# A change to a kernel

A Trainium2 kernel in raw Bass. Each change is traced through the code before it is run; then its result is given, and at the end why.

## The inputs

The reference program's inputs, by name, type and shape:

~~~text
x: float32 [4096, 128]
adj: float32 [4096, 4096]
L0_gnn_W1: float32 [128, 128]
L0_gnn_b1: float32 [128]
L0_gnn_W2: float32 [128, 128]
L0_gnn_b2: float32 [128]
L1_gnn_ff0_w: float32 [2, 128, 128]
L1_gnn_ff1_w: float32 [2, 128, 128]
L1_gnn_attn_w: float32 [2, 256]
L1_gnn_g1: float32 [128]
L1_gnn_b1: float32 [128]
L1_gnn_g2: float32 [128]
L1_gnn_b2: float32 [128]
~~~

## The kernel

This version passes the check below. Parts that the changes do not touch are left out, as marked.

~~~python
import math
from contextlib import ExitStack
import concourse.bass as bass
from concourse import mybir
F32 = mybir.dt.float32
BF16 = mybir.dt.bfloat16
U8 = mybir.dt.uint8
I32 = mybir.dt.int32
ALU = mybir.AluOpType
ACT = mybir.ActivationFunctionType
AX_X = mybir.AxisListType.X
P = 128
GW = 512
BPG = GW // P
WIDE = 1024
JB = 2
RING = 4
SLOPE = 0.01
WINDOW = 48.0
LN_EPS = 1e-5
# ... lines 21 to 30 left out
def at_turn(count):
    if isinstance(count, Count):
        assert count.start >= 0, count.start
        return count.turn * count.step + count.start
    return count
def bcast(column, n):
    return column.unsqueeze(2).broadcast_to([column.shape[0], column.shape[1], n])
def build(nc, t, out):
    N, C = t["adj"].shape[0], t["W1"].shape[0]
    K = (t["weights"].shape[1] - C - 6) // (3 * C + 2)
    B = N // P
# ... lines 42 to 45 left out
    G = N // WIDE
    GB = WIDE // P
    NC = B // JB
# ... lines 49 to 54 left out
    with ctx:
        block_scope = ctx
        def sb(name, shape, dtype, scope=None):
            return (scope or block_scope).enter_context(nc.sbuf_tensor(name, shape, dtype))
        def sem(name):
            return block_scope.enter_context(nc.semaphore(name))
        W = sb("W", [P, 4, B, C], F32)
# ... lines 62 to 68 left out
        Z0, X1, Z1, ACC = range(4)
# ... lines 70 to 75 left out
        mixed = sb("mixed", [P, K, 2 * C + 1], F32)
# ... lines 77 to 81 left out
        half = sb("half", [P, B], F32)
# ... lines 83 to 97 left out
        early_st = sb("early_st", [P, GB], F32)
        early_rows = sb("early_rows", [GB, P], F32)
# ... lines 100 to 114 left out
        factor = sb("factor", [P, B], F32)
        capped = sb("capped", [P, GB], F32)
        log_part = sb("log_part", [P, GB], F32)
        has_sum = sb("has_sum", [P, GB], F32)
        drop = sb("drop", [P, GB], F32)
        fdrop = sb("fdrop", [P, GB], F32)
        inv = sb("inv", [P, GB], F32)
        sumsq = sb("sumsq", [P, GB], F32)
        rs = sb("rs", [P, GB], F32)
        fin_bn = sb("fin_bn", [P, GB, 6], F32)
        fin_mv = sb("fin_mv", [P, GB, 2], F32)
        fin_scale = sb("fin_scale", [P, GB], F32)
        fin_shift = sb("fin_shift", [P, GB], F32)
# ... lines 128 to 133 stand in the diff
        colacc = xT0
        raw_sums = xT0
        dinv_row = W[:, X1, :, :].rearrange("p b c -> p (b c)")
        rowbuf = W[:, Z1:ACC + 1, :, :].rearrange("p u b c -> p u (b c)")
        first = ExitStack()
# ... lines 139 to 155 left out
        A = sb("A", [P, B, 2 * C + 1], F32)
        numS = sb("numS", [P, WIDE], F32)
        mix = sb("mix", [P, GB, 2, C], F32)
        squares = sb("squares", [P, GB, C], F32)
        final = sb("final", [P, GB, C], F32)
        ps = ctx.enter_context(nc.psum_tensor("ps", [P, 8, GW], F32))
        def sems(names):
            return [sem(name) for name in names.split()]
        x_loaded = [sem(f"x_loaded{k}") for k in range(XP)]
        first_loaded, consts, skip_loaded, ident_ready, zeros_ready, skip_step, skip_ready = sems(
            "first_loaded consts skip_loaded ident_ready zeros_ready skip_step skip_ready")
        row_loaded = sems("row_loaded0 row_loaded1")
        half_loaded = sems("half_loaded0 half_loaded1")
        col_loaded = [sem(f"col_loaded{s}") for s in range(RING)]
        mask_stored = sems("mask_stored0 mask_stored1")
        mask_loaded = [sem(f"mask_loaded{s}") for s in range(TS)]
        xw_done, xw_ready, rowsum_done, deg_step, deg_ready, root_ready = sems(
            "xw_done xw_ready rowsum_done deg_step deg_ready root_ready")
        stat_ready, diag_ready, dinv_ready, pe_block, agg_done, h_summed, hT_ready, hw_done, g_ready, g_copied, mask_made, tile_step = sems(
            "stat_ready diag_ready dinv_ready pe_block agg_done h_summed hT_ready hw_done g_ready g_copied mask_made tile_step")
        own_ready, colown_done, colacc_done, colrow_ready, colpart_step = sems(
            "own_ready colown_done colacc_done colrow_ready colpart_step")
        weights_done, weights_read, gain_mix_ready, mix_step, products_ready, consts_ready, centred = sems(
            "weights_done weights_read gain_mix_ready mix_step products_ready consts_ready centred")
        raw_ready, tr_done, rows_ready, stats_ready, moments_ready, scale_ready, r2_ready, pool_step = sems(
            "raw_ready tr_done rows_ready stats_ready moments_ready scale_ready r2_ready pool_step")
        x1_ready, st_done, st_step, st_ready, s_turned, s_copied, s_stored = sems(
            "x1_ready st_done st_step st_ready s_turned s_copied s_stored")
        z_moved, early_step, early_ready, early_turned, early_copied, early_stored = sems(
            "z_moved early_step early_ready early_turned early_copied early_stored")
        span_turned, top_step, top_done = sems("span_turned top_step top_done")
        mix_turned, mixT_ready, mix_done, mix_ready, z_done, z_read = sems(
            "mix_turned mixT_ready mix_done mix_ready z_done z_read")
        span_step, span_ready, npass_step, npass_ready = sems("span_step span_ready npass_step npass_ready")
        gref_step, below_ready, inside_step, exp_ready, weigh_step, yw_ready = sems(
            "gref_step below_ready inside_step exp_ready weigh_step yw_ready")
        row_in, row_capped, row_ready, relu_made, t_made, chunk_done = sems(
            "row_in row_capped row_ready relu_made t_made chunk_done")
        ref_step, drop_ready, factor_ready, kept = sems("ref_step drop_ready factor_ready kept")
        num_copied, fold_done, fold_read, inv_ready, att_made, squared, rs_step, rs_ready = sems(
            "num_copied fold_done fold_read inv_ready att_made squared rs_step rs_ready")
        y_scaled, y_ready, exp_y_ready, part_summed, sum_ready = sems(
            "y_scaled y_ready exp_y_ready part_summed sum_ready")
# ... lines 199 to 206 stand in the diff
        def block_of(tensor, b):
            return tensor[:, bass.ds(b, 1), :].rearrange("p o n -> p (o n)")
        def row_of(tensor, g):
            return tensor[:, bass.ds(g * GW, GW)]
        def bank(g):
# ... lines 212 to 214 left out
        def group(k):
            return slice(k * BPG, (k + 1) * BPG)
        def cols(k, n=P):
            return slice(k * n, (k + 1) * n)
# ... lines 219 to 235 left out
        PHASE = NC
# ... lines 237 to 246 left out
        def blocks_of(k, part=None):
            lo = k * GB + (0 if part is None else part * BPG)
            return slice(lo, lo + (GB if part is None else BPG))
        def half_of(part):
            return slice(part * BPG, (part + 1) * BPG)
        def mixed_half(part, which):
            return mix[:, half_of(part), bass.ds(which, 1), :].rearrange("p b o c -> p b (o c)")
# ... lines 254 to 259 stand in the diff
        block = ctx.enter_context(nc.Block())
        @block.sync
        def _(sp):
            for k in range(XP):
                sp.dma_start(xT0[:, cols(k, N // XP)], t["xT"][:, cols(k, N // XP)]).then_inc(x_loaded[k], 16)
            for b in range(B):
                u = b % RING
                sp.wait_ge(rowsum_done, b + 1)
                for lo, hi in row_parts(b):
                    sp.dma_start(rowbuf[:, b % 2, lo:hi], adj_rows[b, :, lo:hi])\
                        .then_inc((row_loaded if hi == N else half_loaded)[b % 2], 16)
                sp.wait_ge(pe_block, b + 1)
                if b >= RING:
                    sp.wait_ge(colacc_done, b - RING + 1)
                sp.dma_start(colbuf[:, u, :], adj_cols[b, :, :]).then_inc(col_loaded[u], 16)
                if b == WEIGHTS_AT:
                    sp.dma_start(weights[:, 0:t["weights"].shape[1]], t["weights"]).then_inc(consts, 16)
            sp.wait_ge(colacc_done, B - 2)
            for u in range(AHEAD):
                sp.wait_ge(rowsum_done, B + ROW_CREDIT)
                sp.dma_start(rowbuf[:, u, :], dram_block(adj_cols, u)).then_inc(row_loaded[u], 16)
            sp.wait_ge(colrow_ready, B - 1)
            sp.dma_start(raw_sums, t["xT"]).then_inc(skip_loaded, 16)
            def reload(u, b, turn):
                sp.wait_ge(pe_block, turn + (1 + MASK_CREDIT))
                sp.wait_ge(mask_made, turn + (1 + MASK_CREDIT))
                sp.dma_start(colbuf[:, u, :], dram_block(adj_cols, b)).then_inc(col_loaded[u], 16)
            for u in range(RING):
                reload(u, AHEAD + u, u)
            for n in range(AHEAD):
                sp.wait_ge(pe_block, RING + n + (1 + MASK_CREDIT))
                sp.wait_ge(mask_made, RING + n + (1 + MASK_CREDIT))
                sp.dma_start(late(n)[0], dram_block(adj_cols, late(n)[1])).then_inc(row_loaded[n], 16)
            with sp.Fori(1, ROUNDS) as i:
# ... lines 294 to 297 left out
            def source_row(h, g):
                sp.dma_start(Rrow[:, g % 2, :], s_dram[bass.ds(h, 1), cols(g, WIDE)].rearrange("o n -> (o n)").partition_broadcast(P))\
                    .then_inc(row_in, 16)
            def store(f, k):
                sp.wait_ge(out_ready, at_turn(f + 1))
                sp.dma_start(out_v[:, blocks_of(k), :], final[:, :, :]).then_inc(stored, 16)
            def phase(q, g, next_h, f):
                for c in range(NC):
                    sp.wait_ge(t_made, at_turn(q * (G * NC) + (g * NC + c + 1)))
                    sp.dma_start(mring[:, c % TS, :, :],
                                 mask_dram[cols(c, JB), :, cols(g, WIDE)].rearrange("b p n -> p b n"))\
                        .then_inc(mask_loaded[c % TS], 16)
                    if c == 6:
                        if isinstance(q, int) and g == 0:
                            sp.wait_ge(s_stored, 16)
                        else:
                            sp.wait_ge(relu_made, at_turn(q * (G * NC) + g * NC))
                        source_row(next_h, (g + 1) % G)
                    if c == NC - 1 and f is not None:
                        store(f, (g - 2) % G)
            for n in range(LATE):
                turn = B - LATE + n
                sp.wait_ge(mask_made, turn + (1 + MASK_CREDIT))
                sp.dma_start(dram_block(mask_dram, late(n)[1]), mtile[:, turn % SN, :]).then_inc(mask_stored[turn % SN], 16)
            sp.wait_ge(early_stored, 16)
            source_row(0, 0)
            sp.wait_ge(agg_done, 2 * NG)
            for s in range(SN):
                sp.wait_ge(mask_stored[s], 16 * (B // SN) + STORE_CREDIT)
            sp.sem_inc(stored, 16)
            n = None
            for g in range(G):
                if g == G - 1:
                    more = more_passes(sp)
                phase(0, g, 0 if g < G - 1 else (more == 0), None)
            with sp.Fori(0, more * 2 + 1) as turn:
                q = Count(turn, 1, 1)
                for g in range(G):
# ... lines 336 to 345 stand in the diff
            pool.memset(ident[:, :], 0.0).then_inc(ident_ready, 1)
            pool.memset(half[:, :], -0.5).then_inc(ident_ready, 1)
            pool.wait_ge(ident_ready, 2)
            pool.affine_select(out=ident[:, :], in_=ident[:, :], compare_op=ALU.not_equal, fill=1.0, base=0,
                               pattern=[[-1, P]], channel_multiplier=1).then_inc(ident_ready, 1)
# ... lines 351 to 355 left out
            pool.memset(mixed[:, :, 2 * C:2 * C + 1], 1.0 / C).then_inc(consts_ready, 1)
            def spread_scale(b):
                pool.wait_ge(diag_ready, b + 1)
                pool.partition_all_reduce(dinv_row[:, cols(b)], diag[:, b % RING, :], P, bass.bass_isa.ReduceOp.add)\
                    .then_inc(dinv_ready, 1)
            for b in range(1, B):
# ... lines 362 to 364 left out
                pool.partition_all_reduce(colrow[:, b % 2, :], colacc[:, cols(b)], P, bass.bass_isa.ReduceOp.add)\
# ... lines 366 to 381 left out
            for k in range(NG):
                own = raw_sums[:, cols(k, GW)]
                pool.tensor_scalar(own, own, b2_col, None, ALU.add).then_inc(skip_step, 1)
                pool.wait_ge(skip_step, k + 1)
                pool.tensor_tensor(own, own, dinv_row[:, cols(k, GW)], ALU.mult).then_inc(skip_ready, 1)
# ... lines 387 to 391 left out
            def scale_rows(k):
                pool.wait_ge(moments_ready, k + 1)
                pstep(pool.tensor_tensor(rstd[:, group(k)], mv[:, group(k), 1], eps_all[:, group(k)], ALU.add))
                pool.tensor_tensor(rstd[:, group(k)], rstd[:, group(k)], half[:, group(k)], ALU.pow).then_inc(scale_ready, 1)
            def scale_again(k, n):
                pool.wait_ge(scale_ready, k + n)
                own = slice(k * BPG, (k + n) * BPG)
                r = r2[:, own]
                pstep(pool.tensor_tensor(r, rstd[:, own], rstd[:, own], ALU.mult))
                pstep(pool.tensor_tensor(r, r, mv[:, own, 1], ALU.mult))
                pstep(pool.tensor_scalar(r, r, LN_EPS, 1.0, ALU.add, ALU.mult))
                pool.tensor_tensor(r, r, half[:, own], ALU.pow).then_inc(r2_ready, n)
# ... lines 404 to 409 left out
            def row_scale(m, part):
                u = m * 2 + part
                pool.wait_ge(squared, at_turn(u + 1))
                pool.sem_inc(pool_gate, 1)
                pool.tensor_scalar(rs[:, half_of(part)], sumsq[:, half_of(part)], 1.0 / C, LN_EPS, ALU.mult, ALU.add)\
                    .then_inc(rs_step, 1)
                pool.wait_ge(rs_step, at_turn(u + 1))
                pool.tensor_tensor(rs[:, half_of(part)], rs[:, half_of(part)], half[:, 0:BPG], ALU.pow).then_inc(rs_ready, 1)
            def final_scale(f):
                pool.wait_ge(fin_moments, at_turn(f + 1))
                pool.sem_inc(pool_gate, 1)
                pool.tensor_scalar(fin_scale[:, :], fin_mv[:, :, 1], LN_EPS, 1.0, ALU.add, ALU.mult).then_inc(fin_step, 1)
                pool.wait_ge(fin_step, at_turn(f + 1))
                pool.tensor_tensor(fin_scale[:, :], fin_scale[:, :], half[:, 0:GB], ALU.pow).then_inc(fin_scaled, 1)
            for g in range(1, G):
                for part in range(2):
                    row_scale(g - 1, part)
            more = more_passes(pool)
            with pool.Fori(0, more * 2 + 1) as turn:
                q = Count(turn, 1, 1)
                for g in range(G):
                    final_scale(q * G + (g - G))
# ... lines 432 to 446 stand in the diff
            act.wait_ge(zeros_ready, 3)
            act.activation(small[:, 10:11], small[:, 9:10], ACT.Sqrt)
            for s in range(SN):
                act.sem_inc(mask_stored[s], STORE_CREDIT)
# ... lines 451 to 453 left out
            for b in range(B):
                parts = row_parts(b)
                for part, (lo, hi) in enumerate(parts):
# ... lines 457 to 466 left out
            for head in range(K):
                at = (1 - head) * C
                act.activation(mixed[:, head, at:at + C], ps[:, 0, cols(head)], ACT.Copy).then_inc(weights_read, 1)
# ... lines 470 to 477 left out
            for turn, (u, b) in enumerate(FIRST_TURNS):
# ... lines 479 to 484 left out
            act.activation(small[:, 11:12], small[:, 8:9], ACT.Exp)
# ... lines 486 to 495 left out
            act.activation(early_rows[:, :], ps[0:GB, 1, 0:P], ACT.Copy).then_inc(early_copied, 1)
# ... lines 497 to 503 left out
            for head in range(K):
                at = head * C
                act.activation(mixed[:, head, at:at + C], ps[:, 1, cols(K + head)], ACT.Copy).then_inc(mix_ready, 1)
# ... lines 507 to 511 left out
            act.dma_start(s_dram.rearrange("k (b p) -> (k b) p", p=P)[GB:K * B, :], s_rows[GB:K * B, :]).then_inc(s_stored, 16)
            def turn_weights(q):
                if not isinstance(q, int):
                    act.wait_ge(relu_made, at_turn(q * (G * NC)))
                act.wait_ge(below_ready, at_turn(q + 1))
                act.activation(ratio[:, :], below[:, :], ACT.Exp, scale=1.0 - SLOPE)
                act.activation(weight[:, :], below[:, :], ACT.Exp, scale=SLOPE).then_inc(exp_ready, 1)
                act.wait_ge(exp_ready, at_turn(q + 1))
            def exp_row(ph, slot):
                act.wait_ge(row_capped, at_turn(ph + 1))
                act.activation(Rrow[:, slot, :], Rrow[:, slot, :], ACT.Exp, scale=1.0 - SLOPE).then_inc(row_ready, 1)
            def relus(q, g, c):
# ... lines 524 to 527 left out
                for j in range(JB):
                    last = act.activation(T[:, c % TS, j, :], Rrow[:, g % 2, :], ACT.Relu,
                                          scale=ratio[:, c * JB + j:c * JB + j + 1], bias=small[:, 8:9])
                last.then_inc(relu_made, 1)
            def exp_factor(q, g):
                act.wait_ge(drop_ready, at_turn(q * G + (g - G + 1)))
                act.activation(factor[:, blocks_of(g)], drop[:, :], ACT.Exp).then_inc(factor_ready, 1)
            def copy_sums(m, k):
                act.wait_ge(chunk_done, at_turn(m * NC + (NC + TS)))
                if not (isinstance(m, int) and m == 0):
                    act.wait_ge(fold_done, at_turn(m * 2))
                lo = (k % 2) * 2
                act.activation(numS[:, :], ps[:, lo:lo + 2, :].rearrange("p a n -> p (a n)"), ACT.Copy).then_inc(num_copied, 2)
            def copy_half(q, part):
                m = q * G + (G - 1)
                if part == 0:
                    act.wait_ge(half_done, at_turn(q + 1))
                    act.wait_ge(fold_done, at_turn(m * 2))
                else:
                    act.wait_ge(chunk_done, at_turn(m * NC + (NC + TS)))
                    act.sem_inc(act_gate, 1)
                act.activation(numS[:, cols(part, GW)], ps[:, (G - 1) % 2 * 2 + part, :], ACT.Copy).then_inc(num_copied, 1)
            def square(m, h, part):
                u = m * 2 + part
                act.wait_ge(att_made, at_turn(u + 1))
                act.sem_inc(act_gate, 1)
                for i in range(part * BPG, (part + 1) * BPG):
                    last = act.activation(squares[:, i, :], mix[:, i, bass.ds(1 - h, 1), :].rearrange("p o c -> p (o c)"),
                                          ACT.Square, accum_out=sumsq[:, i:i + 1])
                last.then_inc(squared, 1)
            def scale_y(m, h, part):
                u = m * 2 + part
                act.wait_ge(rs_ready, at_turn(u + 1))
                act.sem_inc(act_gate, 1)
                for i in range(part * BPG, (part + 1) * BPG):
                    last = act.activation(mix[:, i, bass.ds(1 - h, 1), :].rearrange("p o c -> p (o c)"),
                                          mix[:, i, bass.ds(h, 1), :].rearrange("p o c -> p (o c)"),
                                          ACT.Copy, scale=rs[:, i:i + 1])
                last.then_inc(y_scaled, 1)
            def exp_y(m, h, part):
                u = m * 2 + part
                act.wait_ge(y_ready, at_turn(u + 1))
                act.sem_inc(act_gate, 1)
                act.activation(mixed_half(part, h), mixed_half(part, 1 - h), ACT.Exp, scale=float(K),
                               bias=exp_shift[:, :]).then_inc(exp_y_ready, 1)
            def final_rows(f, k, dst, part):
                if part == 0:
                    act.wait_ge(fin_shifted, at_turn(f + 1))
                    act.wait_ge(stored, at_turn(f * 16 + 16))
                    act.sem_inc(act_gate, 1)
                for i in range(part * BPG, (part + 1) * BPG):
                    last = act.activation(final[:, i, :], W[:, bass.ds(dst, 1), k * GB + i, :].rearrange("p o c -> p (o c)"),
                                          ACT.Identity, scale=fin_scale[:, i:i + 1], bias=fin_shift[:, i:i + 1])
                if part == 1:
                    last.then_inc(out_ready, 1)
            def ending(s, m, h, k, finish, last_pass):
# ... lines 584 to 591 left out
                if s in (14, 18):
                    exp_y(m, h, (s - 14) // 4)
                if s in (25, 26) and finish:
                    final_rows(m - 2, k, ACC - 3 * h, s - 25)
            turn_weights(0)
            exp_row(0, 0)
            for g in range(G):
                for c in range(NC):
# ... lines 600 to 606 stand in the diff
                            ending(c + PHASE * (back - 1), g - back, 0, g - back, False, None)
            copy_half(0, 0)
            more = more_passes(act)
            with act.Fori(0, more * 2 + 1) as turn:
                q = Count(turn, 1, 1)
                turn_weights(q)
                for g in range(G):
                    for c in range(NC):
# ... lines 615 to 621 stand in the diff
                            ending(c + PHASE * (back - 1), q * G + (g - back), h, (g - back) % G, True, q - 1)
# ... lines 623 to 642 stand in the diff
            v.sem_inc(mask_made, MASK_CREDIT)
            v.sem_inc(t_made, TS)
            v.memset(zeros[:, :], 0.0).then_inc(zeros_ready, 1)
            v.memset(small[:, 8:9], -1.0).then_inc(zeros_ready, 1)
            v.memset(small[:, 9:10], 1.0).then_inc(zeros_ready, 1)
            v.memset(exp_shift[:, :], 1.0 - LOG_K).then_inc(zeros_ready, 1)
            v.wait_ge(ident_ready, 4)
            DS = 7
            for b in range(B):
# ... lines 652 to 655 left out
                else:
                    before, own, rest = (b - 1) % RING, cols(b), slice((b + 1) * P, N)
                    if b == 1:
                        v.tensor_copy(colacc[:, own], colbuf[:, before, own]).then_inc(colown_done, 1)
                    else:
                        v.wait_ge(colacc_done, b - 1)
                        v.tensor_tensor(colacc[:, own], colacc[:, own], colbuf[:, before, own], ALU.add).then_inc(colown_done, 1)
# ... lines 663 to 686 left out
                v.reciprocal(small[:, 4:5], small[:, 3:4]).then_inc(deg_step, 1)
# ... lines 688 to 700 left out
                own = colbuf[:, u, cols(b)]
# ... lines 702 to 715 left out
            def add_first_bias(k):
                v.wait_ge(agg_done, k + 1)
                v.wait_ge(dinv_ready, (k + 1) * BPG)
# ... lines 719 to 740 left out
            for head in range(K):
                at = (1 - head) * C
                v.tensor_reduce(row_mean[:, head:head + 1], mixed[:, head, at:at + C], AX_X, ALU.add).then_inc(mix_step, 1)
# ... lines 744 to 750 left out
            def add_self(block, b):
                own = block[:, bass.ds(b * P, P)]
                v.tensor_tensor(own, own, ident[:, :], ALU.add).then_inc(own_ready, 1)
            def make_mask(turn, block, b, tile, stored):
                v.wait_ge(mask_stored[tile], stored)
                v.tensor_scalar(mtile[:, tile, :], block, 0.0, None, ALU.is_gt).then_inc(tile_step, 1)
                v.wait_ge(tile_step, turn + 1)
                own = mtile[:, tile, bass.ds(b * P, P)]
                v.tensor_tensor(own, own, ident_u8[:, :], ALU.max).then_inc(mask_made, 1)
# ... lines 760 to 789 left out
            def add_features(k):
                v.wait_ge(agg_done, NG + k + 1)
                v.wait_ge(skip_ready, k + 1)
                own = raw_sums[:, cols(k, GW)]
                v.tensor_tensor(own, ps[:, k, :], own, ALU.add).then_inc(raw_ready, 1)
# ... lines 795 to 812 left out
            for k in range(NG - 1):
# ... lines 814 to 818 left out
                if k == EARLY - 3:
# ... lines 820 to 822 left out
                    v.tensor_tensor(early_st[:, :], ps[:, 0, 0:2 * K * GB].rearrange("p (b m) -> p m b", m=2 * K)[:, 0, :],
                                    rstd[:, 0:GB], ALU.mult).then_inc(early_step, 1)
                    v.wait_ge(early_step, 1)
                    v.tensor_tensor(early_st[:, :], early_st[:, :], r2[:, 0:GB], ALU.mult).then_inc(early_step, 1)
# ... lines 827 to 873 left out
            def weigh(q, c):
                if not isinstance(q, int):
                    v.wait_ge(chunk_done, at_turn(q * (G * NC) + (c + 1 + TS - NC)))
# ... lines 877 to 880 left out
            def mask(q, g, c):
                at = q * (G * NC) + (g * NC + c)
                v.wait_ge(mask_loaded[c % TS], at_turn(q * (G * NC // TS * 16) + (g * (NC // TS) + c // TS + 1) * 16))
# ... lines 884 to 904 left out
            def reference(q, h, new_head, g, s):
                at = q * (G * 4) + (g * 4 + 2 * G - 4 * G)
                own = ref[:, blocks_of(g)]
# ... lines 908 to 930 left out
            def take_sums(m, k, part, first_pass, bank=4):
                u = m * 2 + part
                v.wait_ge(fold_done, at_turn(u + 1))
                blocks = blocks_of(k, part)
                if first_pass:
                    v.tensor_copy(A[:, blocks, :], ps[:, 4:4 + BPG, 0:2 * C + 1]).then_inc(fold_read, 1)
                else:
                    if part == 0:
                        v.wait_ge(factor_ready, at_turn(m - (G - 2)))
                        v.wait_ge(kept, at_turn(m - (G - 2)))
                    for i, b in enumerate(range(k * GB + part * BPG, k * GB + (part + 1) * BPG)):
                        last = v.scalar_tensor_tensor(out=A[:, b, :], in0=ps[:, bank + i, 0:2 * C + 1], scalar=factor[:, b:b + 1],
                                                      in1=A[:, b, :], op0=ALU.mult, op1=ALU.add)
                    last.then_inc(fold_read, 1)
            def mix_rows(m, h, k, part):
                u = m * 2 + part
                v.wait_ge(fold_read, at_turn(u + 1))
                v.reciprocal(inv[:, half_of(part)], A[:, blocks_of(k, part), 2 * C]).then_inc(inv_ready, 1)
                v.wait_ge(inv_ready, at_turn(u + 1))
                v.sem_inc(dve_gate, 1)
# ... lines 951 to 956 left out
            def add_bias(m, h, part):
                u = m * 2 + part
                v.wait_ge(y_scaled, at_turn(u + 1))
                v.sem_inc(dve_gate, 1)
                y = mixed_half(part, 1 - h)
                v.tensor_tensor(y, y, head_slice(y_bias, h).unsqueeze(1).broadcast_to([P, BPG, C]), ALU.add).then_inc(y_ready, 1)
            def elu(m, h, k, part, stage):
                u = m * 2 + part
                blocks = blocks_of(k, part)
                total = plane(ACC - 3 * h, blocks)
                if stage == 0:
                    v.wait_ge(y_ready, at_turn(u + 1))
                    v.sem_inc(dve_gate, 1)
                    v.scalar_tensor_tensor(out=total, in0=mixed_half(part, 1 - h), scalar=-1.0 / K,
                                           in1=plane(X1 + 2 * h, blocks), op0=ALU.max, op1=ALU.add).then_inc(part_summed, 1)
                else:
                    v.wait_ge(exp_y_ready, at_turn(u + 1))
                    v.wait_ge(part_summed, at_turn(u + 1))
                    v.sem_inc(dve_gate, 1)
                    v.scalar_tensor_tensor(out=total, in0=mixed_half(part, h), scalar=1.0 / K,
                                           in1=total, op0=ALU.min, op1=ALU.add).then_inc(sum_ready, 1)
            def final_stats(m, h, k, part):
                f = m - 2
                v.wait_ge(sum_ready, at_turn(m * 2 + part + 1))
                v.sem_inc(dve_gate, 1)
                for i in range(part * BPG, (part + 1) * BPG):
                    last = v.bn_stats(fin_bn[:, i, :], W[:, bass.ds(ACC - 3 * h, 1), k * GB + i, :].rearrange("p o c -> p (o c)"))
                last.then_inc(fin_stats, 1)
            def final_moments(f):
                v.wait_ge(fin_stats, at_turn(f * 2 + 2))
                v.sem_inc(dve_gate, 1)
# ... lines 988 to 1027 left out
            for r in range(Z_FIRST, Z_FIRST + Z_MOVED):
                v.wait_ge(z_done, r + 1)
                for i in range(2):
                    b = 2 * r + i
                    last = v.tensor_scalar(W[:, Z0:Z1 + 1:2, b, :],
                                           ps[:, 2 + r % Z_BANKS, cols(i, 2 * C)].rearrange("p (h c) -> p h c", h=K),
                                           rstd[:, b:b + 1], None, ALU.mult)
                last.then_inc(z_moved, 1)
            for g in range(G):
                if g == G - 1:
                    more = more_passes(v)
                for c in range(NC):
                    mask(0, g, c)
                    if g == 0:
                        if c + 1 < NC:
# ... lines 1043 to 1057 left out
                    if g == 2 and c == 5:
                        v.memset(A[:, blocks_of(G - 1), :], 0.0).then_inc(kept, 1)
                        v.memset(factor[:, blocks_of(G - 1)], 1.0).then_inc(factor_ready, 1)
# ... lines 1061 to 1063 left out
                    if g == G - 1:
                        if c == 9:
                            v.tensor_copy(gref[:, CUR:CUR + 1], gref[:, bass.ds(more == 0, 1)]).then_inc(gref_step, 1)
                        if c == 10:
                            v.wait_ge(gref_step, 3)
# ... lines 1069 to 1075 stand in the diff
            with v.Fori(0, more * 2 + 1) as turn:
                q = Count(turn, 1, 1)
                weigh_weights(q)
                weigh(q, 0)
                for g in range(G):
                    for c in range(NC):
                        mask(q, g, c)
                        if g == 0 and c + 1 < NC:
# ... lines 1084 to 1088 left out
                        if g == G - 1:
                            if c == 9:
                                v.tensor_copy(gref[:, CUR:CUR + 1], gref[:, bass.ds(turn + 1 == more, 1)]).then_inc(gref_step, 1)
                            if c == 10:
                                v.wait_ge(gref_step, at_turn(q * 2 + 3))
# ... lines 1094 to 1160 stand in the diff
                return pe.matmul(*args, skip_group_check=True, **kw)
            def zero_banks(start, stop, k):
                return multiply(ps[:, k, :], zeros[:, 0:P], zeros[:, :], start=start, stop=stop)
            def aggregate(u, blocks):
                for k in range(NG):
                    last = multiply(ps[:, k, :], stat[:, u, :], blocks[:, u, cols(k, GW)], start=False, stop=False)
                return last
            def times_w2(k):
                pe.wait_ge(hT_ready, k + 1)
                for ib in range(BPG):
                    last = multiply(ps[:, k, cols(ib)], hT[:, k % HB, cols(ib)], w2[:, :], start=True, stop=True)
                last.then_inc(hw_done, 1)
            pe.sem_inc(pe_block, COL_CREDIT)
            pe.sem_inc(chunk_done, TS)
            pe.wait_ge(first_loaded, 16)
            for k in range(NG):
                pe.wait_ge(x_loaded[k * XP // NG], 16)
                for b in range(k * BPG, (k + 1) * BPG):
                    last = multiply(ps[:, k, cols(b % BPG)], xT0[:, cols(b)], w1[:, :], start=True, stop=True)
# ... lines 1180 to 1196 left out
            for i in range(NG + SN):
                k = i
                if k < NG:
                    last = multiply(ps[:, k, :], stat[:, u, :], colbuf[:, u, cols(k, GW)], start=False, stop=k < NG - 1)
                    last.then_inc(agg_done if k < NG - 1 else pe_block, 1)
                if k == NG - 1:
                    multiply(ps[:, k, 0:2], zeros[:, 0:P], zeros[:, 0:2], start=False, stop=True).then_inc(agg_done, 1)
# ... lines 1204 to 1273 left out
            for k in range(2, NG):
# ... lines 1275 to 1281 left out
                if k == EARLY:
                    pe.wait_ge(x1_ready, 2)
                    pe.transpose(ps[0:GB, 1, 0:P], early_st[:, :], ident[:, :]).then_inc(early_turned, 1)
# ... lines 1285 to 1310 left out
            multiply(ps[:, 7, 0:2 * K], ones[0:2 * K, :], top_diag[:, :], start=True, stop=True).then_inc(top_done, 1)
# ... lines 1312 to 1315 left out
            def chunk(q, g, c):
                pe.wait_ge(t_made, at_turn(q * (G * NC) + (g * NC + c + TS + 1)))
                if g == 0:
                    pe.wait_ge(yw_ready, at_turn(q * NC + (c + 1)))
# ... lines 1320 to 1330 left out
            def chunk_half(q, g, c, part):
                if part == 0:
                    pe.wait_ge(t_made, at_turn(q * (G * NC) + (g * NC + c + TS + 1)))
# ... lines 1334 to 1338 left out
                elif c == NC - 1:
                    last.then_inc(half_done, 1)
            def fold_sums(m, h, part):
                u = m * 2 + part
                pe.wait_ge(num_copied, at_turn(u + 1))
                if not (isinstance(u, int) and u == 0):
                    pe.wait_ge(fold_read, at_turn(u))
                for ib in range(BPG):
                    last = multiply(ps[:, 4 + ib, 0:2 * C + 1], numS[:, cols(part * BPG + ib)],
                                    mixed[:, bass.ds(h, 1), :].rearrange("p o c -> p (o c)"), start=True, stop=True)
                last.then_inc(fold_done, 1)
# ... lines 1350 to 1352 left out
            def halves(q, h):
                for c in range(SPLIT, NC):
# ... lines 1355 to 1357 left out
            for g in range(G):
                for c in range(NC):
# ... lines 1360 to 1369 left out
            with pe.Fori(0, more * 2 + 1) as turn:
                q = Count(turn, 1, 1)
                for g in range(G):
                    for c in range(NC):
                        if g == G - 1 and c >= SPLIT:
                            chunk_half(q, g, c, 0)
                        else:
                            chunk(q, g, c)
                        ending(c, q * G + (g - 1), (turn >= more) if g >= 1 else (turn > more), g >= 1)
                halves(q, turn >= more)
# ... lines 1380 to 1387 stand in the diff
    import numpy as np
    from concourse import bacc
    from concourse.bass_utils import run_bass_kernel_spmd
    ff0, ff1, attn = np.asarray(L1_gnn_ff0_w), np.asarray(L1_gnn_ff1_w), np.asarray(L1_gnn_attn_w)
    heads, c = ff0.shape[0], ff0.shape[1]
# ... lines 1393 to 1406 left out
~~~

## The check

Each version is built for the chip and then run in the instruction-level simulator with its race detector on. The run must end, and the outputs must be finite and agree with the reference within bounds. A version can fail by a data race, a semaphore race, a deadlock, NaN or inf, wrong values, a read of memory that it has not written, or a refusal by the build. The simulator fills memory that was never written with NaN and refuses most reads of bytes that still belong to an earlier tile. The race detector takes semaphore waits and drains, with what follows from them, as order. Queue order serves between TensorE's matmuls and transposes, except in the row-tile case below; on another engine it does not order a compute instruction's write after an earlier compute instruction's read, whatever the distance. It also counts as data races, when nothing orders them, two engines on one PSUM bank and 32-partition quadrant, reads included; two matmuls from different row tiles of one tiling mode into one bank and quadrant; and two Pool instructions in which different Q7 cores both read or both write the same 16 partitions, the cores being counted from each operand's start partition. A wait on an engine's compute instruction covers its earlier compute instructions. Most reads of SBUF or PSUM bytes last written under another tensor's name are refused, padding included.

## Change 1, to the kernel above

~~~diff
--- before.py
+++ after.py
@@ -128,6 +128,7 @@
         tail_bn = sb("tail_bn", [P, GB, 6], F32)
         tail_mv = sb("tail_mv", [P, GB, 2], F32)
         tail_scale = sb("tail_scale", [P, GB], F32)
+        tail_shift = sb("tail_shift", [P, BPG], F32)
         exp_shift = sb("exp_shift", [P, 1], F32)
         x1 = W[:, X1, :, :]
         xT0 = W[:, Z0, :, :].rearrange("p b c -> p (b c)")
@@ -199,8 +200,8 @@
         fin_stats, fin_moments, fin_step, fin_scaled, fin_shifted, out_ready, stored = sems(
             "fin_stats fin_moments fin_step fin_scaled fin_shifted out_ready stored")
         act_gate, dve_gate, pool_gate, sp_gate = sems("act_gate dve_gate pool_gate sp_gate")
-        half_done, tail_mixed, tail_stats, tail_moments, tail_step, tail_scaled, tail_ready = sems(
-            "half_done tail_mixed tail_stats tail_moments tail_step tail_scaled tail_ready")
+        half_done, tail_mixed, tail_stats, tail_moments, tail_step, tail_scaled, tail_shifted, tail_written, tail_ready = sems(
+            "half_done tail_mixed tail_stats tail_moments tail_step tail_scaled tail_shifted tail_written tail_ready")
         adj_rows = t["adj"].rearrange("(b p) n -> b p n", p=P)
         adj_cols = t["adjT"].rearrange("(b p) n -> b p n", p=P)
         out_v = out.rearrange("(b p) c -> p b c", p=P)
@@ -254,6 +255,7 @@
         tail_rows = numS[:, :].rearrange("p (b c) -> p b c", c=C)
         SPLIT = NC - TS
         LOG_K = math.log(K)
+        PIECES = [slice(0, BPG), slice(BPG, BPG + 2), slice(BPG + 2, GB)]
         TAIL_BANK = 0
         def plane(which, blocks):
             return W[:, bass.ds(which, 1), blocks, :].rearrange("p o b c -> p (o b) c")
@@ -336,10 +338,10 @@
                     phase(q, g, (turn >= more) if g < G - 1 else (turn + 1 >= more), q * G + (g - G))
             last_phase = Count(more, 2 * G, 2 * G - 1)
             store(last_phase - 3, G - 2)
-            for part in range(2):
-                sp.wait_ge(tail_ready, part + 1)
-                sp.dma_start(out_v[:, blocks_of(G - 1, part), :], tail_rows[:, half_of(part), :]).then_inc(stored, 16)
-            sp.wait_ge(stored, at_turn((last_phase + 1) * 16))
+            for n, own in enumerate(PIECES):
+                sp.wait_ge(*((tail_written, 1) if n == 0 else (tail_ready, n)))
+                sp.dma_start(out_v[:, (G - 1) * GB + own.start:(G - 1) * GB + own.stop, :], tail_rows[:, own, :]).then_inc(stored, 16)
+            sp.wait_ge(stored, at_turn((last_phase + 2) * 16))
             sp.sem_inc(sp_gate, 1)
         @block.gpsimd
         def _(pool):
@@ -432,15 +434,22 @@
                     for part in range(2):
                         row_scale(q * G + (g - 1), part)
             last_phase = Count(more, 2 * G, 2 * G - 1)
-            row_scale(last_phase, 0)
+            def tail_row_scale(n):
+                own = PIECES[n]
+                pool.wait_ge(squared, at_turn(last_phase * 2 + (n + 1)))
+                pool.sem_inc(pool_gate, 1)
+                pool.tensor_scalar(rs[:, own], sumsq[:, own], 1.0 / C, LN_EPS, ALU.mult, ALU.add).then_inc(rs_step, 1)
+                pool.wait_ge(rs_step, at_turn(last_phase * 2 + (n + 1)))
+                pool.tensor_tensor(rs[:, own], rs[:, own], half[:, own], ALU.pow).then_inc(rs_ready, 1)
+            tail_row_scale(0)
             final_scale(last_phase - 3)
-            row_scale(last_phase, 1)
-            for part in range(2):
-                own = tail_scale[:, half_of(part)]
-                pool.wait_ge(tail_moments, part + 1)
-                pool.tensor_scalar(own, tail_mv[:, half_of(part), 1], LN_EPS, 1.0, ALU.add, ALU.mult).then_inc(tail_step, 1)
-                pool.wait_ge(tail_step, part + 1)
-                pool.tensor_tensor(own, own, half[:, 0:BPG], ALU.pow).then_inc(tail_scaled, 1)
+            tail_row_scale(1)
+            tail_row_scale(2)
+            for n, own in enumerate(PIECES):
+                pool.wait_ge(tail_moments, n + 1)
+                pool.tensor_scalar(tail_scale[:, own], tail_mv[:, own, 1], LN_EPS, 1.0, ALU.add, ALU.mult).then_inc(tail_step, 1)
+                pool.wait_ge(tail_step, n + 1)
+                pool.tensor_tensor(tail_scale[:, own], tail_scale[:, own], half[:, own], ALU.pow).then_inc(tail_scaled, 1)
         @block.scalar
         def _(act):
             act.dma_start(w1[:, :], t["W1"]).then_inc(first_loaded, 16)
@@ -600,7 +609,7 @@
                     relus(0, g, c)
                     if g == 0 and TS <= c + 1 < TS + ZR - Z_WAITING:
                         read_z(Z_WAITING + c + 1 - TS)
-                    if c == 13:
+                    if c == (13 if g < G - 1 else NC - 1):
                         exp_row(g + 1, (g + 1) % 2)
                     for back in (2, 1):
                         if g >= back:
@@ -615,7 +624,7 @@
                         relus(q, g, c)
                         if c == 8:
                             exp_factor(q, g)
-                        if c == 13:
+                        if c == (13 if g < G - 1 else NC - 1):
                             exp_row(q * G + (g + 1), (g + 1) % 2)
                         for back in (2, 1):
                             h = (turn >= more) if g >= back else (turn > more)
@@ -623,20 +632,32 @@
                 copy_half(q, 0)
             last_phase = Count(more, 2 * G, 2 * G - 1)
             previous = last_phase - 1
-            def tail_square(part):
-                for i in range(part * BPG, (part + 1) * BPG):
+            def tail_square(n):
+                for i in range(PIECES[n].start, PIECES[n].stop):
                     act.wait_ge(tail_mixed, i + 1)
                     last = act.activation(squares[:, i, :], mix[:, i, 0, :], ACT.Square, accum_out=sumsq[:, i:i + 1])
                 last.then_inc(squared, 1)
+            def tail_exp(n):
+                act.wait_ge(y_ready, at_turn(last_phase * 2 + (n + 1)))
+                act.sem_inc(act_gate, 1)
+                act.activation(mix[:, PIECES[n], 1, :], mix[:, PIECES[n], 0, :], ACT.Exp, scale=float(K),
+                               bias=exp_shift[:, :]).then_inc(exp_y_ready, 1)
             scale_y(previous, 1, 1)
             exp_y(previous, 1, 1)
             tail_square(0)
             copy_half(Count(more, 2, 1), 1)
-            exp_y(last_phase, 1, 0)
+            tail_exp(0)
             tail_square(1)
+            tail_square(2)
+            tail_exp(1)
             final_rows(previous - 2, G - 2, ACC - 3, 0)
-            exp_y(last_phase, 1, 1)
+            tail_exp(2)
             final_rows(previous - 2, G - 2, ACC - 3, 1)
+            act.wait_ge(tail_shifted, 1)
+            for i in range(BPG):
+                last = act.activation(tail_rows[:, i, :], W[:, Z0, (G - 1) * GB + i, :], ACT.Identity,
+                                      scale=tail_scale[:, i:i + 1], bias=tail_shift[:, i:i + 1])
+            last.then_inc(tail_written, 1)
         @block.vector
         def _(v):
             v.sem_inc(rowsum_done, ROW_CREDIT)
@@ -1069,7 +1090,7 @@
                             set_window(1, more == 0)
                         if c in (10, 11):
                             set_inside(1, more == 0, c - 10)
-                        if c == 12:
+                        if c == NC - 1:
                             cap_row(G, 0)
                     elif c == 12:
                         cap_row(g + 1, (g + 1) % 2)
@@ -1094,67 +1115,100 @@
                                 set_window(q + 1, turn + 1 >= more)
                             if c in (10, 11):
                                 set_inside(q + 1, turn + 1 >= more, c - 10)
-                            if c == 12:
+                            if c == NC - 1:
                                 cap_row(q * G + G, 0)
                         elif c == 12:
                             cap_row(q * G + (g + 1), (g + 1) % 2)
             last_phase = Count(more, 2 * G, 2 * G - 1)
             previous = last_phase - 1
-            def tail_mix(part):
-                v.wait_ge(fold_read, at_turn(last_phase * 2 + part + 1))
-                v.reciprocal(inv[:, half_of(part)], A[:, blocks_of(G - 1, part), 2 * C]).then_inc(inv_ready, 1)
-                v.wait_ge(inv_ready, at_turn(last_phase * 2 + part + 1))
+            def tail_sums(n):
+                own = PIECES[n]
+                for i in range(own.start, own.stop):
+                    b = (G - 1) * GB + i
+                    v.wait_ge(fold_done, at_turn(last_phase * 2 + (2 + i - BPG)))
+                    last = v.scalar_tensor_tensor(out=A[:, b, :], in0=ps[:, TAIL_BANK + i - BPG, 0:2 * C + 1],
+                                                  scalar=factor[:, b:b + 1], in1=A[:, b, :], op0=ALU.mult, op1=ALU.add)
+                last.then_inc(fold_read, 1)
+            def tail_mix(n):
+                own = PIECES[n]
+                v.wait_ge(fold_read, at_turn(last_phase * 2 + (n + 1)))
+                v.reciprocal(inv[:, own], A[:, (G - 1) * GB + own.start:(G - 1) * GB + own.stop, 2 * C]).then_inc(inv_ready, 1)
+                v.wait_ge(inv_ready, at_turn(last_phase * 2 + (n + 1)))
                 v.sem_inc(dve_gate, 1)
-                for i in range(part * BPG, (part + 1) * BPG):
+                for i in range(own.start, own.stop):
                     b = (G - 1) * GB + i
                     v.scalar_tensor_tensor(out=mix[:, i, :, :], in0=A[:, b, 0:2 * C].rearrange("p (o c) -> p o c", o=2),
                                            scalar=inv[:, i:i + 1], in1=W[:, X1:X1 + 2, b, :],
                                            op0=ALU.mult, op1=ALU.add).then_inc(tail_mixed, 1)
-            def tail_y(part):
-                v.wait_ge(rs_ready, at_turn(last_phase * 2 + part + 1))
+            def tail_y(n):
+                v.wait_ge(rs_ready, at_turn(last_phase * 2 + (n + 1)))
                 v.sem_inc(dve_gate, 1)
-                for i in range(part * BPG, (part + 1) * BPG):
+                for i in range(PIECES[n].start, PIECES[n].stop):
                     last = v.scalar_tensor_tensor(out=mix[:, i, 0, :], in0=mix[:, i, 1, :], scalar=rs[:, i:i + 1],
                                                   in1=y_bias[:, 1, :], op0=ALU.mult, op1=ALU.add)
                 last.then_inc(y_ready, 1)
-            def tail_norm(part):
-                v.wait_ge(sum_ready, at_turn(last_phase * 2 + part + 1))
+            def tail_elu(n, stage):
+                own = PIECES[n]
+                blocks = slice((G - 1) * GB + own.start, (G - 1) * GB + own.stop)
+                total = W[:, Z0, blocks, :]
+                if stage == 0:
+                    v.wait_ge(y_ready, at_turn(last_phase * 2 + (n + 1)))
+                    v.sem_inc(dve_gate, 1)
+                    v.scalar_tensor_tensor(out=total, in0=mix[:, own, 0, :], scalar=-1.0 / K, in1=W[:, ACC, blocks, :],
+                                           op0=ALU.max, op1=ALU.add).then_inc(part_summed, 1)
+                else:
+                    v.wait_ge(exp_y_ready, at_turn(last_phase * 2 + (n + 1)))
+                    v.wait_ge(part_summed, at_turn(last_phase * 2 + (n + 1)))
+                    v.sem_inc(dve_gate, 1)
+                    v.scalar_tensor_tensor(out=total, in0=mix[:, own, 1, :], scalar=1.0 / K, in1=total,
+                                           op0=ALU.min, op1=ALU.add).then_inc(sum_ready, 1)
+            def tail_norm(n):
+                own = range(PIECES[n].start, PIECES[n].stop)
+                v.wait_ge(sum_ready, at_turn(last_phase * 2 + (n + 1)))
                 v.sem_inc(dve_gate, 1)
-                for i in range(part * BPG, (part + 1) * BPG):
+                for i in own:
                     last = v.bn_stats(tail_bn[:, i, :], W[:, Z0, (G - 1) * GB + i, :])
                 last.then_inc(tail_stats, 1)
-                v.wait_ge(tail_stats, part + 1)
-                for i in range(part * BPG, (part + 1) * BPG):
+                v.wait_ge(tail_stats, n + 1)
+                for i in own:
                     last = v.bn_aggr(tail_mv[:, i, :], tail_bn[:, i, :])
                 last.then_inc(tail_moments, 1)
-            def tail_write(part):
-                v.wait_ge(tail_scaled, part + 1)
-                for i in range(part * BPG, (part + 1) * BPG):
+            def tail_write(n):
+                v.wait_ge(tail_scaled, n + 1)
+                for i in range(PIECES[n].start, PIECES[n].stop):
                     last = v.tensor_scalar(tail_rows[:, i, :], W[:, Z0, (G - 1) * GB + i, :], tail_mv[:, i, 0:1],
                                            tail_scale[:, i:i + 1], ALU.subtract, ALU.mult)
                 last.then_inc(tail_ready, 1)
             elu(previous, 1, G - 2, 0, 1)
+            final_stats(previous, 1, G - 2, 0)
             add_bias(previous, 1, 1)
             for stage in range(2):
                 elu(previous, 1, G - 2, 1, stage)
             take_sums(last_phase, G - 1, 0, False)
             tail_mix(0)
-            for part in range(2):
-                final_stats(previous, 1, G - 2, part)
+            final_stats(previous, 1, G - 2, 1)
             final_moments(previous - 2)
             tail_y(0)
-            take_sums(last_phase, G - 1, 1, False, TAIL_BANK)
-            tail_mix(1)
+            for n in (1, 2):
+                tail_sums(n)
+                tail_mix(n)
             final_shift(previous - 2)
-            for stage in range(2):
-                elu(last_phase, 1, G - 1, 0, stage)
-            tail_norm(0)
             tail_y(1)
             for stage in range(2):
-                elu(last_phase, 1, G - 1, 1, stage)
+                tail_elu(0, stage)
+            tail_y(2)
+            for stage in range(2):
+                tail_elu(1, stage)
+            tail_norm(0)
+            for stage in range(2):
+                tail_elu(2, stage)
             tail_norm(1)
-            for part in range(2):
-                tail_write(part)
+            tail_norm(2)
+            v.wait_ge(tail_scaled, 1)
+            v.scalar_tensor_tensor(out=tail_shift[:, :], in0=tail_mv[:, 0:BPG, 0], scalar=-1.0, in1=tail_scale[:, 0:BPG],
+                                   op0=ALU.mult, op1=ALU.mult).then_inc(tail_shifted, 1)
+            tail_write(1)
+            tail_write(2)
         @block.tensor
         def _(pe):
             def multiply(*args, **kw):
@@ -1380,8 +1434,8 @@
             last_phase = Count(more, 2 * G, 2 * G - 1)
             pe.wait_ge(num_copied, at_turn(last_phase * 2 + 2))
             for ib in range(BPG):
-                last = multiply(ps[:, TAIL_BANK + ib, 0:2 * C + 1], numS[:, cols(BPG + ib)], mixed[:, 1, :], start=True, stop=True)
-            last.then_inc(fold_done, 1)
+                multiply(ps[:, TAIL_BANK + ib, 0:2 * C + 1], numS[:, cols(BPG + ib)], mixed[:, 1, :], start=True, stop=True)\
+                    .then_inc(fold_done, 1)
 _INS = ["xT", "adj", "adjT", "W1", "weights"]
 def kernel(x, adj, L0_gnn_W1, L0_gnn_b1, L0_gnn_W2, L0_gnn_b2, L1_gnn_ff0_w, L1_gnn_ff1_w, L1_gnn_attn_w,
            L1_gnn_g1, L1_gnn_b1, L1_gnn_g2, L1_gnn_b2):
~~~

### Trace

1. Hunks in order.
- `tail_shift` [P, 4] F32 is added, with semaphores `tail_shifted` and `tail_written`.
- `PIECES` is blocks 0:4, 4:6, 6:8 (BPG = 4, GB = 8).
- SP: three tail stores instead of two; the last wait on `stored` uses last_phase + 2.
- Pool: three `tail_row_scale` pieces and three scale pieces.
- Scalar and Vector: `exp_row` and `cap_row` move to c == NC-1 in phase G-1.
- Scalar tail: `tail_square` and `tail_exp` by piece, plus a write of rows 0:4 of `tail_rows`.
- Vector tail: `tail_sums`, `tail_mix`, `tail_y`, `tail_elu`, `tail_norm` and `tail_write` by piece; `final_stats` part 0 moves up.
- TensorE: the four tail folds each increment `fold_done`.

2. `stored`: one credit of 16, then stores f = 0 .. last_phase-3, giving (last_phase-1)*16. Three tail stores give (last_phase+2)*16, the new constant. Earlier `final_rows` waits precede the tail DMAs through `out_ready`. The count closes.

3. `fold_done`, with L = last_phase*2: part 0 brings L+1 and the four folds bring L+2 to L+5. `tail_sums` waits `2 + i - BPG`: i=4 gives 2, i=5 gives 3, i=7 gives 5. The bank read is `TAIL_BANK + i - BPG` = 0..3, matching `TAIL_BANK + ib`. Could Vector read bank 0 while TensorE writes bank 1? Yes, but the Trainium skill's PSUM page makes a collision a matter of bank and quadrant, so different banks are safe. Before writing, TensorE waits `num_copied` at L+2, which covers Scalar's copies out.

4. Other counts. `fold_read`: `take_sums` L+1, then `tail_sums` L+2 and L+3; `tail_mix(n)` waits L+n+1. `inv_ready`, `squared`, `rs_step`, `rs_ready`, `y_ready`, `exp_y_ready`, `part_summed` and `sum_ready` all start at L after `previous` part 1 and rise once per piece. `tail_mixed` rises per block to 8 and `tail_square` waits i+1. Consistent.

5. Does `tail_mix(0)` overwrite `mix` blocks 0:4 while Vector still reads them in `elu(previous, 1, G - 2, 0, 1)`? The moved `final_stats(previous, 1, G - 2, 0)` waits that instruction's `sum_ready`. For blocks 4:8, `final_stats(..., 1)` waits the part 1 sum before `tail_mix(1)`. Vector's earlier `inv` reads are covered through `y_scaled`. Closed.

6. `mix` plane 0 is read by `tail_square`, then overwritten by `tail_y` after `rs_ready`, which follows `squared`. Plane 1 is read by `tail_y`, then overwritten by `tail_exp` after `y_ready`. `tail_elu` stage 1 waits `exp_y_ready` and `part_summed`. The planes are Z0 = ACC-3 and ACC = X1+2, as in `elu` with h=1. `rs` and `sumsq` reuse: `scale_y(previous, 1, 1)` waits `rs_ready`, so Pool has finished reading `sumsq`; Scalar's reads of `rs` precede `squared`, which Pool awaits.

7. `fin_bn` blocks 0:4 are rewritten slightly earlier than before. The preceding moments read them, and the rewrite needs that read finished. The printed act `final_rows` for the preceding f sits at s = 25 and 26, thus inside the last phase and behind `fin_shifted`. The Vector shift for that f therefore lies in the loop too; it needs `fin_scaled`, itself behind `fin_moments`. Ordered, as far as the printed lines go.

8. Row write by Scalar: `tail_rows` 0:4 is `numS` columns 0:512, read by TensorE's part 0 folds. `tail_shifted` comes from Vector after it waited `fold_done` in `take_sums`, so the read is over. `tail_shift` = -mean*scale, and Identity computes x*scale + shift: the value equals (x-mean)*scale. `tail_scale` is ordered by Vector's `tail_scaled` wait. Vector writes rows 4:8 after all four folds were awaited. SP waits `tail_written` 1 for piece 0 and `tail_ready` 1 and 2 for the rest.

9. Deadlock in the tail? Scalar: square 0, copy half 1, exp 0 (needs `tail_y(0)`), squares 1 and 2, exp 1, rows, exp 2, rows, `tail_shifted`. Vector: `tail_y(0)` needs only square 0. `tail_mix(1)` and `(2)` need the copy. `tail_y(1)` needs square 1, behind exp 0, already fed. `tail_elu(1)` needs exp 1, fed by `tail_y(1)`. `tail_elu(2)` needs exp 2, behind `final_rows` part 0, whose `fin_shifted` Vector issued earlier. Pool serves row scale 0, `final_scale`, then 1 and 2, in the order they arise. No cycle.

10. `cap_row` at c = 15: Scalar issues `relus(…, 15)` before `exp_row`, so Vector's mask for 15 can run first. Could Vector's ending at c = 15 wait for Scalar's ending at c = 15, behind `exp_row`? The printed Scalar endings fall at s = 14, 18, 25 and 26, none at 15 or 31; the others are left out.

11. Does the next `source_row` share `row_in` with a pending `cap_row` wait? SP issues it at c = 6 of the next pass after `t_made` ≥ 64q+7, with TS of credit. For TS = 4 that means 64q+3 masks, past `cap_row`. For TS = 8 it means 64q-1 masks, before the moved `cap_row`, and the `relu_made` wait does not cover it either; that would be a semaphore race unless SP's new increment is ordered after those that the `cap_row` wait counts. TS is left out. The store at SP's c = 15, against `final_rows` at c = 10, suits TS = 4 but does not prove it.

12. New operands: fp32 slices on their own engines, same partitions; Pool touches SBUF only. `half[:, own]` is memset over all B columns. `tail_shift` adds 16 bytes of data.

13. The tail counts and orders close. The riskiest new access is Scalar's write over `numS` columns 0:512, closed by `tail_shifted` behind `fold_done`. The remaining risk is the moved `cap_row` against `row_in`, dependent on TS. A pass is the forecast.

Verdict before the run: it passes the check (chance of passing: 69 in 100).

### Result

The version passed the check. It also gave the right result on a Trainium2 chip.

## Why change 1 passed

A near version failed with a semaphore race:

~~~text
SemaphoreRace: SP (I-816) waits for semaphore $234 tail_ready >= 1, which can be met by Activation (I-3035) (incremented it to 1) and also by DVE (I-6577) (incremented it to 2): on hardware the wait may pass after either.
~~~

From that version to this one:

~~~diff
--- before.py
+++ after.py
@@ -201,6 +201,6 @@
             "fin_stats fin_moments fin_step fin_scaled fin_shifted out_ready stored")
         act_gate, dve_gate, pool_gate, sp_gate = sems("act_gate dve_gate pool_gate sp_gate")
-        half_done, tail_mixed, tail_stats, tail_moments, tail_step, tail_scaled, tail_shifted, tail_ready = sems(
-            "half_done tail_mixed tail_stats tail_moments tail_step tail_scaled tail_shifted tail_ready")
+        half_done, tail_mixed, tail_stats, tail_moments, tail_step, tail_scaled, tail_shifted, tail_written, tail_ready = sems(
+            "half_done tail_mixed tail_stats tail_moments tail_step tail_scaled tail_shifted tail_written tail_ready")
         adj_rows = t["adj"].rearrange("(b p) n -> b p n", p=P)
         adj_cols = t["adjT"].rearrange("(b p) n -> b p n", p=P)
@@ -340,5 +340,5 @@
             store(last_phase - 3, G - 2)
             for n, own in enumerate(PIECES):
-                sp.wait_ge(tail_ready, n + 1)
+                sp.wait_ge(*((tail_written, 1) if n == 0 else (tail_ready, n)))
                 sp.dma_start(out_v[:, (G - 1) * GB + own.start:(G - 1) * GB + own.stop, :], tail_rows[:, own, :]).then_inc(stored, 16)
             sp.wait_ge(stored, at_turn((last_phase + 2) * 16))
@@ -658,5 +658,5 @@
                 last = act.activation(tail_rows[:, i, :], W[:, Z0, (G - 1) * GB + i, :], ACT.Identity,
                                       scale=tail_scale[:, i:i + 1], bias=tail_shift[:, i:i + 1])
-            last.then_inc(tail_ready, 1)
+            last.then_inc(tail_written, 1)
         @block.vector
         def _(v):
~~~

The delicate place is the output store of the last phase. Its pieces now have two producers: Scalar writes `tail_rows` blocks 0:4, and Vector writes 4:6 and 6:8 in `tail_write(1)` and `tail_write(2)`. Nothing printed orders Vector's pieces after Scalar's or after SP's wait for piece 0: `tail_write` waits only `tail_scaled`. SP therefore takes one semaphore per producer, and `sp.wait_ge(*((tail_written, 1) if n == 0 else (tail_ready, n)))` gives it. `tail_written` is raised only by Scalar; `tail_ready` only by Vector, once per piece, so values 1 and 2 each have one meaning.

The near version had `last.then_inc(tail_ready, 1)` on Scalar and waited `tail_ready` at `n + 1`. The message names exactly this: SP's wait for 1 can be met by Activation or by DVE. The rule, for increments of one size as here, is that an increment which a wait does not count must be ordered after that wait or after the increments that it counts. On a chip, Vector finishing first would let SP store blocks 0:4 before Scalar wrote them; that outcome was not run.

Scalar's overwrite of `numS` is held by the `fold_done` wait in `take_sums`, ahead of `tail_shifted`. The final wait also fits: 16 of credit, last_phase - 2 earlier stores and three tail stores give (last_phase + 2) * 16.

The trace in hindsight. The forecast was right. Step 8 came nearest: "SP waits `tail_written` 1 for piece 0 and `tail_ready` 1 and 2 for the rest". It recorded the split but never asked what one shared semaphore would do, and step 13 ranked the `numS` overwrite as the riskiest access instead. Steps 10 and 11 rest on what is not printed: the value of TS, the rest of `ending`, and where `row_in` is waited for. Their choice of TS = 4 or 8 is inferred. The pass settles for the simulator that the moved `cap_row` and `exp_row` neither deadlock nor race at the shapes run; it does not print TS. The chip run shows only a right result.

To carry over. When a change gives one piece of a buffer to a second engine, check whether both producers raise the semaphore its consumer counts; where a wait counts only one of them, and the other's increment is ordered neither after that wait nor after the counted increment, order that increment or give each producer its own semaphore.
